# A change to a kernel

A Trainium2 kernel in Tile for eight cores. Each change is traced through the code before it is run; then its result is given, and at the end why.

## The inputs

From the reference program:

~~~python
kernel_name = 'mk_cond_seq_d2_seqx_r2_e56039'
~~~

The reference program's inputs, by name, type and shape, before any split over the cores:

~~~text
x: bfloat16 [8, 1024, 512]
cond_1024: bfloat16 [8, 512]
L0_cond_Wqkv: bfloat16 [512, 1536]
L0_cond_bqkv: bfloat16 [1536]
L0_cond_Wproj: bfloat16 [512, 512]
L0_cond_bproj: bfloat16 [512]
L0_cond_W1: bfloat16 [512, 2048]
L0_cond_b1: bfloat16 [2048]
L0_cond_W2: bfloat16 [2048, 512]
L0_cond_b2: bfloat16 [512]
L0_cond_Wt: bfloat16 [512, 3072]
L0_cond_bt: bfloat16 [3072]
L0_cond_g1: bfloat16 [512]
L0_cond_be1: bfloat16 [512]
L0_cond_g2: bfloat16 [512]
L0_cond_be2: bfloat16 [512]
L1_cond_w_proj: bfloat16 [1024, 512]
L1_cond_b_proj: bfloat16 [1024]
L1_cond_rms_weight: bfloat16 [512]
~~~

## The kernel

This version passes the check below.

~~~python
from collections import deque
import concourse.bass as bass
from concourse import mybir
from concourse.masks import make_identity
BF = mybir.dt.bfloat16
F32 = mybir.dt.float32
ALU = mybir.AluOpType
ACT = mybir.ActivationFunctionType
AX = mybir.AxisListType
CHUNKS = [(0, 256), (256, 256), (512, 128), (640, 128), (768, 128), (896, 128)]
SPLIT = 33
MAGIC = 12582912.0
EPS_Q = 1e-5
def input_shard_spec():
    return {
        "x": (("core_a", "core_b", "hbm"), None, None),
        "cond_1024": (("core_a", "core_b", "hbm"), None),
    }
def kernel(tc, ins, outs):
    nc = tc.nc
    out = outs[0]
    g = lambda n: ins["L0_cond_" + n]
    l1 = lambda n: ins["L1_cond_" + n]
    x_d = ins["x"][0]
    c_d = ins["cond_1024"]
    PE, SC, DV = mybir.EngineType.PE, mybir.EngineType.Activation, mybir.EngineType.DVE
    from contextlib import ExitStack
    es = ExitStack()
    with es:
        P = es.enter_context(tc.sbuf_pool(name="const", bufs=1))
        w2b = es.enter_context(tc.sbuf_pool(name="work2", bufs=2))
        w1b = es.enter_context(tc.sbuf_pool(name="work1", bufs=1))
        sm = es.enter_context(tc.sbuf_pool(name="small", bufs=4))
        U = es.enter_context(tc.sbuf_pool(name="union", bufs=1))
        KB = 1024
        O_WT, O_WQKV, O_HT, O_XB, O_XN, O_WPJ, O_WL = 0, 24 * KB, 36 * KB, 44 * KB, 52 * KB, 56 * KB, 60 * KB
        O_WQ = 68 * KB
        O_PT = 70 * KB
        def pt_tile():
            return U.tile([128, 2, 512], BF, name="pt", tag="pt", bufs=10, offset=O_PT)
        ps_s = es.enter_context(tc.psum_pool(name="ps_s", bufs=3))
        ps_o = es.enter_context(tc.psum_pool(name="ps_o", bufs=1))
        ps_d = es.enter_context(tc.psum_pool(name="ps_d", bufs=1))
        def stile():
            return ps_s.tile([128, 2, 512], F32, name="s", tag="s")
        rowc = P.tile([4, 128], BF, name="rowc")
        rows = P.tile([44, 128], BF, name="rows")
        rows2 = P.tile([36, 128], BF, name="rows2")
        R = {}
        def ld_rows(eng, tile_, base, name, ap, off, n):
            eng.dma_start(
                out=tile_[off : off + n, :], in_=ap.rearrange("(a p) -> a p", p=128)
            )
            R[name] = base + off
        xb = U.tile([128, 8, 512], BF, name="xb", offset=O_XB)
        x_t = x_d.rearrange("(t p) f -> p t f", p=128)
        wt = U.tile([128, 4, 3072], BF, name="wt", offset=O_WT)
        wt_t = g("Wt").rearrange("(k p) n -> p k n", p=128)
        wqkv = U.tile([128, 4, 1536], BF, name="wqkv", offset=O_WQKV)
        wqkv_t = g("Wqkv").rearrange("(k p) n -> p k n", p=128)
        nc.sync.dma_start(out=xb[:, 0:2, :], in_=x_t[:, 0:2, :])
        ld_rows(nc.scalar, rowc, 0, "c", c_d[0], 0, 4)
        nc.sync.dma_start(out=xb[:, 2:4, :], in_=x_t[:, 2:4, :])
        ld_rows(nc.scalar, rows, 4, "bqkv", g("bqkv"), 32, 12)
        ld_rows(nc.scalar, rows, 4, "bt", g("bt"), 0, 24)
        nc.sync.dma_start(out=wt[:, :, 0:1024], in_=wt_t[:, :, 0:1024])
        def ld_qk(c0):
            for o in (c0, 512 + c0):
                nc.sync.dma_start(out=wqkv[:, :, o : o + 256], in_=wqkv_t[:, :, o : o + 256])
        ld_qk(0)
        nc.sync.dma_start(out=wqkv[:, :, 1024:1536], in_=wqkv_t[:, :, 1024:1536])
        nc.sync.dma_start(out=xb[:, 4:6, :], in_=x_t[:, 4:6, :])
        nc.sync.dma_start(out=xb[:, 6:8, :], in_=x_t[:, 6:8, :])
        ld_qk(256)
        ld_rows(nc.sync, rows2, 48, "g2", g("g2"), 0, 4)
        ld_rows(nc.sync, rows2, 48, "be2", g("be2"), 4, 4)
        ld_rows(nc.sync, rows2, 48, "b1", g("b1"), 8, 16)
        ld_rows(nc.sync, rows2, 48, "bp1", l1("b_proj"), 24, 8)
        ld_rows(nc.sync, rows2, 48, "rmsw", l1("rms_weight"), 32, 4)
        nc.sync.dma_start(out=wt[:, :, 1024:2048], in_=wt_t[:, :, 1024:2048])
        nc.sync.dma_start(out=wt[:, :, 2048:3072], in_=wt_t[:, :, 2048:3072])
        wpj = U.tile([128, 4, 512], BF, name="wpj", offset=O_WPJ)
        nc.sync.dma_start(out=wpj[:], in_=g("Wproj").rearrange("(k p) n -> p k n", p=128))
        bcs = P.tile([128, 5, 512], BF, name="bcs")
        for i, ap in enumerate(
            [g("bt")[1024:1536], g("bt")[2560:3072], g("bproj"), g("b2"), c_d[0]]
        ):
            nc.sync.dma_start(out=bcs[:, i, :], in_=ap[0:512].partition_broadcast(128))
        wl = U.tile([128, 8, 512], BF, name="wl", offset=O_WL)
        nc.sync.dma_start(out=wl[:], in_=l1("w_proj").rearrange("(a p) n -> p a n", p=128))
        w1 = P.tile([128, 4, 2048], BF, name="w1")
        nc.sync.dma_start(out=w1[:], in_=g("W1").rearrange("(k p) n -> p k n", p=128))
        w2 = P.tile([128, 16, 512], BF, name="w2")
        nc.sync.dma_start(out=w2[:], in_=g("W2").rearrange("(k p) n -> p k n", p=128))
        idb = P.tile([128, 128], BF, name="idb")
        make_identity(nc, idb[:])
        ld_rows(nc.gpsimd, rows, 4, "g1", g("g1"), 24, 4)
        ld_rows(nc.gpsimd, rows, 4, "be1", g("be1"), 28, 4)
        idf = P.tile([128, 128], F32, name="idf")
        mhalf = P.tile([128, 8], F32, name="mhalf")
        nc.vector.memset(mhalf[:], -0.5)
        onesf = P.tile([128, 128], F32, name="onesf")
        nc.vector.memset(onesf[:], 1.0)
        vaug = P.tile([128, 8, 16, 33], BF, name="vaug")
        nc.vector.memset(vaug[:, :, :, 32:33], 1.0)
        with tc.manual_schedule(engines={PE, SC, DV}):
            cols = P.tile([128, 48], F32, name="cols")
            cols2 = P.tile([128, 36], F32, name="cols2")
            warm = U.tile([128, 512], BF, name="warm", offset=O_WQ)
            nc.vector.memset(warm[:], 0.0)
            wps_ = stile()
            def warmup(n):
                for _ in range(n):
                    nc.tensor.matmul(wps_[:, 0, :], warm[:, 0:128], warm[:], start=True, stop=True)
            mv0 = sm.tile([128, 4, 2], F32, name="mv0")
            def bn0(t):
                st = sm.tile([128, 6], F32, name="st", tag="st")
                nc.vector.bn_stats(st[:], xb[:, t, :])
                nc.vector.bn_aggr(mv0[:, t, :], st[:])
            ve0 = sm.tile([128, 4], F32, name="ve0")
            rs0 = sm.tile([128, 4], F32, name="rs0")
            def pow0(o):
                nc.vector.tensor_scalar(
                    ve0[:, o : o + 2], mv0[:, o : o + 2, 1], 1e-5, None, op0=ALU.add
                )
                nc.gpsimd.tensor_tensor(
                    rs0[:, o : o + 2], ve0[:, o : o + 2], mhalf[:, 0:2], op=ALU.pow
                )
            warmup(6)
            bn0(0)
            bn0(1)
            pow0(0)
            tps = stile()
            rps = tps[:, 0, :].bitcast(BF)
            nc.tensor.transpose(rps[:, 0:4], rowc[:, :], idb[0:4, 0:4])
            bn0(2)
            nc.vector.tensor_copy(cols[:, 0:4], rps[:, 0:4])
            bn0(3)
            def col(n, i=0, m=1):
                r = R[n] + i
                return cols[:, r : r + m] if r < 48 else cols2[:, r - 48 : r - 48 + m]
            th = sm.tile([128, 4], F32, name="th")
            nc.scalar.activation(th[:], col("c", 0, 4), ACT.Tanh, scale=0.5)
            sc1 = sm.tile([128, 4], F32, name="sc1")
            nc.vector.tensor_scalar(sc1[:], th[:], 0.5, 0.5, op0=ALU.mult, op1=ALU.add)
            sc = P.tile([128, 4], BF, name="sc")
            nc.vector.tensor_tensor(sc[:], sc1[:], col("c", 0, 4), op=ALU.mult)
            scb = U.tile([128, 4, 128], BF, name="scb", offset=O_WQ + KB)
            pow0(2)
            warmup(2)
            nc.tensor.transpose(rps[:, 4:48], rows[:, :], idb[0:44, 0:44])
            warmup(6)
            def tp_cols(ps, js):
                for n, j in enumerate(js):
                    for k in range(4):
                        nc.tensor.matmul(
                            ps[:, n : n + 1],
                            wt[:, k, j * 128 : (j + 1) * 128],
                            sc[:, k : k + 1],
                            start=(k == 0),
                            stop=(k == 3),
                        )
            def mod_pre(j0, nm):
                if nm in bt1s:
                    return bt1s[nm]
                bt1 = P.tile([128, 4], F32, name="bt1" + nm)
                nc.vector.tensor_scalar(bt1[:], col("bt", j0 + 4, 4), 1.0, None, op0=ALU.add)
                bt1s[nm] = bt1
                return bt1
            bt1s = {}
            def mod_coef(ps, j0, gn, bn, nm):
                bt1 = mod_pre(j0, nm)
                s1 = sm.tile([128, 4], F32, name="s1" + nm)
                nc.vector.tensor_tensor(s1[:], ps[:, 4:8], bt1[:], op=ALU.add)
                sh = sm.tile([128, 4], F32, name="sh" + nm)
                nc.vector.tensor_tensor(sh[:], ps[:, 0:4], col("bt", j0, 4), op=ALU.add)
                a = P.tile([128, 4], F32, name="a" + nm)
                nc.vector.tensor_tensor(a[:], s1[:], col(gn, 0, 4), op=ALU.mult)
                b = P.tile([128, 4], F32, name="b" + nm)
                nc.vector.tensor_tensor(b[:], s1[:], col(bn, 0, 4), op=ALU.mult)
                nc.vector.tensor_tensor(b[:], b[:], sh[:], op=ALU.add)
                return a, b
            tp1 = stile()[:, 0, :]
            tp_cols(tp1, range(0, 8))
            tail_mode = [False]
            def ln_stats(srcs, nm):
                n = len(srcs)
                mv = sm.tile([128, 4, 2], F32, name="mv" + nm, tag="mv")
                for i, s in enumerate(srcs):
                    st = sm.tile([128, 6], F32, name="st", tag="st")
                    nc.vector.bn_stats(st[:], s)
                    nc.vector.bn_aggr(mv[:, i, :], st[:])
                ve = sm.tile([128, 4], F32, name="ve" + nm, tag="ve")
                nc.vector.tensor_scalar(ve[:, 0:n], mv[:, 0:n, 1], 1e-5, None, op0=ALU.add)
                rs = sm.tile([128, 4], F32, name="rs" + nm, tag="rs")
                nc.gpsimd.tensor_tensor(rs[:, 0:n], ve[:, 0:n], mhalf[:, 0:n], op=ALU.pow)
                return mv, rs
            hT = U.tile([128, 4, 1024], BF, name="hT", offset=O_HT)
            qT = [P.tile([128, 1024], BF, name=f"qT{j}") for j in range(4)]
            kT = [P.tile([128, 1024], BF, name=f"kT{j}") for j in range(4)]
            xns = {}
            def ln1_norm(G, pr):
                if pr == 0:
                    xns[G] = U.tile([128, 4, 512], BF, name=f"xn{G}", offset=O_XN)
                xn = xns[G]
                ts = [4 * G + 2 * pr, 4 * G + 2 * pr + 1]
                if G == 0:
                    mv, rs = mv0, rs0
                else:
                    mv, rs = ln_stats([xb[:, t, :] for t in ts], f"g{G}{pr}")
                o = 2 * pr if G == 0 else 0
                for i, t in enumerate(ts):
                    nc.vector.tensor_scalar(
                        xn[:, 2 * pr + i, :], xb[:, t, :], mv[:, o + i, 0:1], rs[:, o + i : o + i + 1],
                        op0=ALU.subtract, op1=ALU.mult,
                    )
            def ln1_tr2(G):
                xn = xns[G]
                pb = stile()[:].rearrange("p a b -> p (a b)").bitcast(BF)
                for k in range(4):
                    for i in range(4):
                        nc.tensor.transpose(
                            pb[:, k * 512 + i * 128 : k * 512 + (i + 1) * 128],
                            xn[:, i, k * 128 : (k + 1) * 128], idb[:],
                        )
                def ev():
                    for k in range(4):
                        dst = hT[:, k, G * 512 : (G + 1) * 512]
                        src = pb[:, k * 512 : (k + 1) * 512]
                        if k % 2 == 0:
                            nc.vector.tensor_scalar(
                                dst, src, a1[:, k : k + 1], b1m[:, k : k + 1],
                                op0=ALU.mult, op1=ALU.add,
                            )
                        else:
                            nc.scalar.activation(
                                dst, src, ACT.Identity,
                                bias=b1m[:, k : k + 1], scale=a1[:, k : k + 1],
                            )
                return ev
            def ln1_tr(G):
                xn = xns[G]
                for kp in range(2):
                    s = stile()
                    for kk in range(2):
                        pb = s[:, kk, :].bitcast(BF)
                        for i in range(4):
                            nc.tensor.transpose(
                                pb[:, i * 128 : (i + 1) * 128],
                                xn[:, i, (kp * 2 + kk) * 128 : (kp * 2 + kk + 1) * 128], idb[:],
                            )
                    for kk in range(2):
                        k = kp * 2 + kk
                        pb = s[:, kk, :].bitcast(BF)
                        dst = hT[:, k, G * 512 : (G + 1) * 512]
                        if kk == 0:
                            nc.vector.tensor_scalar(
                                dst, pb[:, 0:512], a1[:, k : k + 1], b1m[:, k : k + 1],
                                op0=ALU.mult, op1=ALU.add,
                            )
                        else:
                            nc.scalar.activation(
                                dst, pb[:, 0:512], ACT.Identity,
                                bias=b1m[:, k : k + 1], scale=a1[:, k : k + 1],
                            )
            def dps():
                return ps_d.tile([128, 512], F32, name="d", tag="d")
            def qk_mm(ps, ft, G):
                for k in range(4):
                    nc.tensor.matmul(
                        ps, wqkv[:, k, ft * 128 : (ft + 1) * 128],
                        hT[:, k, G * 512 : (G + 1) * 512], start=(k == 0), stop=(k == 3),
                    )
            def qk_ev(dst, ps, ft, G, act=False):
                if act:
                    nc.scalar.activation(
                        dst[:, G * 512 : (G + 1) * 512], ps, ACT.Identity, bias=col("bqkv", ft)
                    )
                else:
                    nc.vector.tensor_scalar(
                        dst[:, G * 512 : (G + 1) * 512], ps, col("bqkv", ft), None, op0=ALU.add
                    )
            def qk_proj(dst, ft, G):
                ps = dps()[:]
                qk_mm(ps, ft, G)
                qk_ev(dst, ps, ft, G)
            def qk_pair(j, G, act=False):
                s = stile()
                qk_mm(s[:, 0, :], 4 + j, G)
                qk_mm(s[:, 1, :], j, G)
                qk_ev(kT[j], s[:, 0, :], 4 + j, G)
                qk_ev(qT[j], s[:, 1, :], j, G, act)
            def qk_pair_post(j, G, qact):
                s = stile()
                qk_mm(s[:, 0, :], 4 + j, G)
                qk_mm(s[:, 1, :], j, G)
                def ev():
                    qk_ev(kT[j], s[:, 0, :], 4 + j, G, True)
                    qk_ev(qT[j], s[:, 1, :], j, G, qact)
                return ev
            def v_mm(ps, t):
                for k in range(4):
                    nc.tensor.matmul(
                        ps, hT[:, k, t * 128 : (t + 1) * 128], wqkv[:, k, 1024:1536],
                        start=(k == 0), stop=(k == 3),
                    )
            def v_ev(ps, t):
                nc.vector.tensor_copy(
                    vaug[:, t, :, 0:32], ps.rearrange("p (h d) -> p h d", d=32)
                )
            def v_proj(t):
                ps = dps()[:]
                v_mm(ps, t)
                v_ev(ps, t)
            def v_pair(t):
                s = stile()
                for i in range(2):
                    v_mm(s[:, i, :], t + i)
                for i in range(2):
                    v_ev(s[:, i, :], t + i)
            ln1_norm(0, 0)
            nc.vector.tensor_copy(cols[:, 4:48], rps[:, 4:48])
            mod_pre(0, "m1")
            ln1_norm(0, 1)
            a1, b1m = mod_coef(tp1, 0, "g1", "be1", "m1")
            ln1_tr(0)
            qk_pair(0, 0, act=True)
            nc.vector.tensor_copy(idf[:], idb[:])
            nc.vector.tensor_copy(scb[:], sc[:].unsqueeze(2).to_broadcast([128, 4, 128]))
            ln1_norm(1, 0)
            ln1_norm(1, 1)
        with tc.manual_schedule(engines={PE, SC}):
            xr = P.tile([128, 8, 512], F32, name="xr")
            rw = P.tile([128, 2, 512], F32, name="rw")
            wrow, srow = (rw[:, i, :] for i in range(2))
            gb = P.tile([128, 2, 512], BF, name="gb")
            gate1, gate2 = (gb[:, i, :] for i in range(2))
            r1 = P.tile([128, 2, 512], BF, name="r1")
            wps = P.tile([128, 4, 512], BF, name="wps")
            b1c = P.tile([128, 16], F32, name="b1c")
            w2s = w2
            a2b = {}
            def f_rows2():
                ps = dps()
                pb = ps[:].bitcast(BF)
                nc.tensor.transpose(pb[:, 0:36], rows2[0:36, :], idb[0:36, 0:36])
                nc.vector.tensor_copy(cols2[:], pb[:, 0:36])
            def f_mod2():
                ps = dps()
                tp_cols(ps, range(12, 20))
                a2, b2 = mod_coef(ps, 12, "g2", "be2", "m2")
                b2b = P.tile([128, 4], BF, name="b2b")
                nc.vector.tensor_copy(b2b[:], b2[:])
                a2b["a2"], a2b["b2b"] = a2, b2b
            def f_w1bias(c, then=None):
                ps = dps()
                fs = slice(8 * c, 8 * c + 8)
                for f in range(8 * c, 8 * c + 8):
                    for k in range(4):
                        nc.tensor.matmul(
                            ps[:, f : f + 1], w1[:, k, f * 128 : (f + 1) * 128],
                            a2b["b2b"][:, k : k + 1], start=(k == 0), stop=(k == 3),
                        )
                if then is not None:
                    then(ps[:, 16:17])
                nc.vector.tensor_tensor(
                    b1c[:, fs], ps[:, fs], col("b1", 8 * c, 8), op=ALU.add
                )
                for k in range(4):
                    cs = w1[:, k, 1024 * c : 1024 * c + 1024]
                    side.appendleft((0, lambda k=k, cs=cs: nc.vector.tensor_scalar(
                        cs, cs, a2b["a2"][:, k : k + 1], None, op0=ALU.mult
                    )))
            def f_gate(dst, c0, bi):
                def f():
                    ps = dps()
                    for k in range(4):
                        nc.tensor.matmul(
                            ps[:], scb[:, k, :], wt[:, k, c0 : c0 + 512],
                            start=(k == 0), stop=(k == 3),
                        )
                    nc.vector.tensor_tensor(dst, ps[:], bcs[:, bi, :], op=ALU.add)
                return f
            bvb = P.tile([128, 4, 128], BF, name="bvb")
            def f_bv():
                nc.vector.tensor_copy(
                    bvb[:], col("bqkv", 8, 4).unsqueeze(2).to_broadcast([128, 4, 128])
                )
                ps = dps()
                for k in range(4):
                    nc.tensor.matmul(
                        ps[:], bvb[:, k, :], wpj[:, k, :], start=(k == 0), stop=(k == 3)
                    )
                rt = w2b.tile([128, 512], BF, name="rt", tag="wq2")
                nc.vector.tensor_tensor(rt[:], ps[:], bcs[:, 2, :], op=ALU.add)
                nc.vector.tensor_tensor(r1[:, 0, :], rt[:], gate1, op=ALU.mult)
                for t in range(8):
                    f_xr(t)
                for k in range(4):
                    nc.vector.tensor_tensor(wps[:, k, :], wpj[:, k, :], gate1, op=ALU.mult)
                nc.gpsimd.tensor_tensor(r1[:, 1, :], bcs[:, 3, :], gate2, op=ALU.mult)
            def f_xr(t):
                nc.gpsimd.tensor_tensor(xr[:, t, :], xb[:, t, :], r1[:, 0, :], op=ALU.add)
            def f_w2s(k0):
                nc.vector.tensor_tensor(
                    w2s[:, k0 : k0 + 2, :], w2[:, k0 : k0 + 2, :],
                    gate2.unsqueeze(1).to_broadcast([128, 2, 512]), op=ALU.mult,
                )
            def f_w2p(k):
                nc.gpsimd.tensor_tensor(w2s[:, k, :], w2[:, k, :], gate2, op=ALU.mult)
            def f_l1_a():
                cb = bcs[:, 4, :]
                am = sm.tile([128, 1], F32, name="am")
                nc.vector.tensor_reduce(
                    am[:], cb, axis=AX.X, op=ALU.max, apply_absolute_value=True
                )
                nc.vector.tensor_scalar(am[:], am[:], EPS_Q, None, op0=ALU.max)
                ivs = P.tile([128, 1], F32, name="ivs")
                nc.vector.tensor_scalar(ivs[:], am[:], 1.0 / 127.0, None, op0=ALU.mult)
                scl = P.tile([128, 1], F32, name="scl")
                nc.vector.reciprocal(scl[:], am[:])
                nc.vector.tensor_scalar(scl[:], scl[:], 127.0, None, op0=ALU.mult)
                cf = w1b.tile([128, 512], F32, name="cf", tag="cbt")
                nc.vector.tensor_scalar(cf[:], cb, scl[:], MAGIC, op0=ALU.mult, op1=ALU.add)
                nc.vector.tensor_scalar(
                    cf[:], cf[:], MAGIC + 127.0, MAGIC - 128.0, op0=ALU.min, op1=ALU.max
                )
                cq = U.tile([128, 512], BF, name="cq", offset=O_WQ)
                nc.vector.tensor_scalar(cq[:], cf[:], -MAGIC, None, op0=ALU.add)
                rsum = P.tile([128, 8], F32, name="rsum")
                a2b["cq"], a2b["rsum"], a2b["ivs"] = cq, rsum, ivs
            def f_l1_s(a):
                jk = w2b.tile([128, 512], BF, name="jk", tag="jk")
                nc.scalar.activation(
                    jk[:], wl[:, a, :], ACT.Abs, accum_out=a2b["rsum"][:, a : a + 1]
                )
            def f_l1_b(ps):
                rs1 = sm.tile([128, 1], F32, name="rs1")
                nc.vector.tensor_reduce(rs1[:], a2b["rsum"][:], axis=AX.X, op=ALU.add)
                nc.tensor.matmul(ps, onesf[:], rs1[:], start=True, stop=True)
                mean = P.tile([128, 1], F32, name="mean")
                nc.vector.tensor_scalar(
                    mean[:], ps, 1.0 / (1024 * 512), EPS_Q, op0=ALU.mult, op1=ALU.max
                )
                hi = P.tile([128, 2], F32, name="hi")
                nc.vector.tensor_scalar(hi[:, 0:1], mean[:], 0.5, None, op0=ALU.mult)
                nc.vector.tensor_scalar(hi[:, 1:2], mean[:], -0.5, None, op0=ALU.mult)
                emb = P.tile([128, 2, 8], F32, name="emb2")
                a2b["emb2"], a2b["mean"], a2b["hi"] = emb, mean, hi
            def f_l1_q(a, i):
                t3 = w2b.tile([128, 512], BF, name="wq3", tag="wq3")
                nc.vector.scalar_tensor_tensor(
                    t3[:], wl[:, a, :], a2b["hi"][:, i : i + 1], a2b["cq"][:],
                    op0=ALU.is_lt if i else ALU.is_gt, op1=ALU.mult,
                    accum_out=a2b["emb2"][:, i, a : a + 1],
                )
            def f_l1_c():
                emb = P.tile([128, 8], F32, name="emb")
                a2b["emb"] = emb
                e2 = a2b["emb2"]
                nc.vector.tensor_tensor(emb[:], e2[:, 0, :], e2[:, 1, :], op=ALU.subtract)
                nc.vector.tensor_scalar(
                    emb[:], emb[:], a2b["mean"][:], a2b["ivs"][:], op0=ALU.mult, op1=ALU.mult
                )
                nc.vector.tensor_tensor(emb[:], emb[:], col("bp1", 0, 8), op=ALU.add)
                wc = P.tile([128, 4], F32, name="wc")
                nc.vector.tensor_scalar(wc[:], emb[:, 0:4], 1.0, None, op0=ALU.add)
                nc.vector.tensor_tensor(wc[:], wc[:], col("rmsw", 0, 4), op=ALU.mult)
                a2b["wc"] = wc
            def f_l1_d(which):
                src = a2b["wc"][:, 0:4] if which == 0 else a2b["emb"][:, 4:8]
                cbt = w1b.tile([128, 4, 128], F32, name="cbt", tag="cbt")
                nc.vector.tensor_copy(cbt[:], src.unsqueeze(2).to_broadcast([128, 4, 128]))
                ps = dps()
                for k in range(4):
                    nc.tensor.matmul(
                        ps[:, k * 128 : (k + 1) * 128], cbt[:, k, :], idf[:],
                        start=True, stop=True,
                    )
                nc.vector.tensor_copy(wrow if which == 0 else srow, ps[:])
            chains = []
            def qt_pair(j):
                s = stile()
                for i in range(2):
                    qk_mm(s[:, i, :], j + i, 1)
                for i in range(2):
                    qk_ev(qT[j + i], s[:, i, :], j + i, 1)
            pre = {
                0: lambda: qk_pair_post(1, 0, True),
                1: lambda: v_pair(0),
                2: lambda: ln1_tr2(1),
                3: lambda: v_pair(4),
                4: lambda: v_pair(6),
                5: lambda: qk_pair_post(2, 0, False),
                6: lambda: qk_pair_post(3, 0, False),
            }
            def l1_fin():
                f_l1_c()
                f_l1_d(0)
            at = {
                0: lambda: v_proj(2),
                1: lambda: v_proj(3),
                2: lambda: qk_proj(kT[0], 4, 1),
                3: lambda: qk_proj(kT[1], 5, 1),
                4: f_rows2,
                5: lambda: qk_proj(kT[2], 6, 1),
                6: lambda: qk_proj(kT[3], 7, 1),
                7: f_mod2,
                8: f_gate(gate1, 1024, 0),
                9: f_gate(gate2, 2560, 1),
                10: f_bv,
                11: lambda: f_w1bias(0),
                12: lambda: qk_proj(qT[0], 0, 1),
                13: lambda: f_w1bias(1, f_l1_b),
                14: lambda: qk_proj(qT[1], 1, 1),
                15: lambda: qk_proj(qT[2], 2, 1),
                16: lambda: qk_proj(qT[3], 3, 1),
            }
            side = deque()
            actq = deque()
            side.append((4, f_l1_a))
            for a in range(8):
                actq.append((5, lambda a=a: f_l1_s(a)))
            for k0 in range(0, 8, 2):
                side.append((12, lambda k0=k0: f_w2s(k0)))
            for a in range(8):
                for i in range(2):
                    side.append((15, lambda a=a, i=i: f_l1_q(a, i)))
            side.append((15, f_l1_c))
            poolq = deque(range(8, 16))
            cond2 = deque([lambda: f_l1_d(0), lambda: f_l1_d(1)])
            def run_need(p):
                if p in pre:
                    return pre.pop(p)()
            def take_side(p):
                if side and p >= side[0][0]:
                    side.popleft()[1]()
            def slot(p):
                if p >= 11 and poolq:
                    f_w2p(poolq.popleft())
                hold = [c for c in chains if c["st"].get("held")]
                if hold:
                    hold[0]["q"].popleft()[2]()
                    hold[0]["p"] = p
                    take_side(p)
                    return
                if p in at:
                    at.pop(p)()
                    take_side(p)
                    return
                if p > 15 and not side and cond2:
                    cond2.popleft()()
                    return
                for ch in sorted(eligible(), key=lambda c: c["q"][0][0] not in ("ot", "proj", "h2")):
                    q = ch["q"]
                    if p >= mlp_from and q[0][0] != "burst" and p >= q[0][1] + ch["p"]:
                        q.popleft()[2]()
                        ch["p"] = p
                        take_side(p)
                        return
                for _ in range(3):
                    take_side(p)
            def eligible():
                r = []
                for i, ch in enumerate(chains):
                    if ch["q"] and not any(
                        c["q"] for c in chains[: i - 1 if ch["small"] else i]
                        if c["small"] == ch["small"]
                    ):
                        r.append(ch)
                return r
            def burst_chain(p):
                if any(c["st"].get("held") for c in chains):
                    return None
                for ch in eligible():
                    if ch["q"][0][0] == "burst" and p >= ch["p"] + ch["q"][0][1] and p > w2_ready:
                        return ch
                return None
            def l1_done():
                while side:
                    side.popleft()[1]()
                while cond2:
                    cond2.popleft()()
            mlp_from, w2_ready = 18, 19
            deferred = []
            def flush():
                d = list(deferred)
                deferred.clear()
                for f in d:
                    f()
            ev_tiles = {}
            tail_cc = []
            def ev_tile(tk):
                return U.tile(
                    [128, 8, 512], BF, name=f"every_{tk}",
                    offset=O_PT + (tk - 6) * 8 * KB if tk >= 6 else O_WT + (tk % 2) * 8 * KB,
                )
            def send(cc, recv, dst, src):
                inc = cc.remote_dma_broadcast_einops(
                    dst[:], src[:], remote_sem=recv, repeat="R p f -> S p R f"
                )
                cc.wait_inc(recv, inc, acquire=[dst[:]])
            def bcast(dst, src):
                if tail_cc:
                    send(tail_cc[0], tail_cc.pop(1), dst, src)
                    return
                with tc.collective(
                    replica_groups=[list(range(8))], shared_outs=[dst[:]], sems=1
                ) as cc:
                    send(cc, cc.sems[0], dst, src)
            def mlp_chunk(ci, p0, last):
                q0, Q = CHUNKS[ci]
                nq = Q // 128
                on = on_tiles[ci]
                t0 = q0 // 128
                st = {"u": 0}
                small = Q == 128
                nsm = ci % 2
                x1 = U.tile(
                    [128, nq, 512], F32, name=f"x1_{ci}",
                    offset=O_HT + ((4 + 2 * nsm) * KB if small else 0),
                )
                o_x1b = (4, 10)[nsm] if small else (ci % 2) * 6
                x1b = U.tile([128, nq, 512], F32, name=f"x1b_{ci}", offset=O_XB + o_x1b * KB)
                onT = U.tile(
                    [128, 4, Q], BF, name=f"onT_{ci}", offset=O_WPJ + ((2 + nsm) * KB if small else 0)
                )
                if small:
                    o_s = (O_WT + 22 * KB, O_WT + 20 * KB)[nsm]
                    xn2 = U.tile([128, nq, 512], BF, name=f"xn2_{ci}", offset=o_s)
                    h2T = U.tile([128, 4, Q], BF, name=f"h2T_{ci}", offset=o_s + KB)
                    o_h = (O_WQKV + 8 * KB, O_WT + 16 * KB)[nsm]
                else:
                    xn2 = w1b.tile([128, 2, 512], BF, name="xn2", tag="xn2")
                    h2T = w1b.tile([128, 4, 256], BF, name="h2T", tag="h2T")
                    o_h = O_WQKV
                h1 = U.tile([128, 16, Q], BF, name=f"h1_{ci}", offset=o_h)
                gT = h1
                def f_ot():
                    ps = dps()
                    pb = ps[:].bitcast(BF)
                    for k in range(4):
                        for qs in range(nq):
                            nc.tensor.transpose(
                                pb[:, k * Q + qs * 128 : k * Q + (qs + 1) * 128],
                                on[:, qs, k * 128 : (k + 1) * 128], idb[:],
                            )
                    nc.vector.tensor_copy(
                        onT[:, :, 0:Q], pb[:, 0 : 4 * Q].rearrange("p (k q) -> p k q", k=4)
                    )
                def f_proj(qs):
                    ps = dps()
                    for k in range(4):
                        nc.tensor.matmul(
                            ps[:], onT[:, k, qs * 128 : (qs + 1) * 128], wps[:, k, :],
                            start=(k == 0), stop=(k == 3),
                        )
                    nc.vector.tensor_tensor(x1[:, qs, :], ps[:], xr[:, t0 + qs, :], op=ALU.add)
                    mv, rs = ln_stats([x1[:, qs, :]], f"c{ci}{qs}")
                    deferred.append(
                        lambda: nc.vector.tensor_scalar(
                            xn2[:, qs, :], x1[:, qs, :], mv[:, 0, 0:1], rs[:, 0:1],
                            op0=ALU.subtract, op1=ALU.mult,
                        )
                    )
                def f_h2():
                    for i in range(nq):
                        (nc.vector if tail_mode[0] else nc.gpsimd).tensor_tensor(x1b[:, i, :], x1[:, i, :], r1[:, 1, :], op=ALU.add)
                    ps = dps()
                    pb = ps[:].bitcast(BF)
                    for k in range(4):
                        for i in range(nq):
                            nc.tensor.transpose(
                                pb[:, k * Q + i * 128 : k * Q + (i + 1) * 128],
                                xn2[:, i, k * 128 : (k + 1) * 128], idb[:],
                            )
                    nc.vector.tensor_copy(
                        h2T[:, :, 0:Q], pb[:, 0 : 4 * Q].rearrange("p (k q) -> p k q", k=4)
                    )
                fpu = 512 // Q
                def w1_mm(ps, u):
                    for i in range(fpu):
                        f = u * fpu + i
                        for k in range(4):
                            nc.tensor.matmul(
                                ps[:, i * Q : (i + 1) * Q], w1[:, k, f * 128 : (f + 1) * 128],
                                h2T[:, k, 0:Q], start=(k == 0), stop=(k == 3),
                            )
                def w1_ev(ps, u):
                    nc.vector.tensor_tensor(
                        h1[:, u * fpu : (u + 1) * fpu, 0:Q],
                        ps.rearrange("p (f q) -> p f q", q=Q),
                        b1c[:, u * fpu : (u + 1) * fpu].unsqueeze(2).to_broadcast([128, fpu, Q]),
                        op=ALU.add,
                    )
                def f_w1(u):
                    st["u"] = u + 1
                    ps = dps()[:]
                    w1_mm(ps, u)
                    w1_ev(ps, u)
                def w1_pair(u):
                    s = stile()
                    for i in range(2):
                        w1_mm(s[:, i, :], u + i)
                    for i in range(2):
                        w1_ev(s[:, i, :], u + i)
                nu = 16 // fpu
                half = nu - 2 if nu == 8 else nu // 2
                hf = half * fpu
                def f_gelu(hh):
                    fs = slice(hf, 16) if hh else slice(0, hf)
                    nc.scalar.activation(gT[:, fs, 0:Q], h1[:, fs, 0:Q], ACT.Gelu)
                def f_burst(qk_next):
                    f_gelu(0)
                    for u in range(half, nu, 2):
                        w1_pair(u)
                    f_gelu(1)
                    r = qk_next()
                    f_w2h(0, 0)
                    f_w2h(0, 1)
                    return r
                def f_w2h(qs, part):
                    st["held"] = part == 0
                    if part == 0:
                        st["d"] = dps()[:]
                    for k in range(part * 8, part * 8 + 8):
                        nc.tensor.matmul(
                            st["d"], gT[:, k, qs * 128 : (qs + 1) * 128], w2s[:, k, :],
                            start=(k == 0), stop=(k == 15),
                        )
                    if part == 1:
                        st["n"] = qs + 1
                        f_fin([qs], st["d"])
                def t_gelu(u, n):
                    nc.scalar.activation(
                        gT[:, u * fpu : (u + n) * fpu, 0:Q], h1[:, u * fpu : (u + n) * fpu, 0:Q], ACT.Gelu
                    )
                def t_w1(u):
                    w1_pair(u)
                    t_gelu(u, 1)
                    t_gelu(u + 1, 1)
                def t_w1s(u):
                    f_w1(u)
                    t_gelu(u, 1)
                def t_w2(part):
                    if part == 0:
                        st["s"] = stile()
                    f_w2(part)
                def tail_items(q):
                    r = []
                    for it in q:
                        if it[0] == "ot":
                            r.append((it[2], 0.5, 0.9))
                        elif it[0] == "proj":
                            r.append((it[2], 1.1, 2.9))
                        elif it[0] == "h2":
                            r.append((it[2], 0.5, 0.9))
                        elif it[0] == "burst":
                            u = st["u"]
                            if u:
                                r.append((lambda u=u: t_gelu(0, u), 0.0, 0.0))
                            if u % 2:
                                r.append((lambda u=u: t_w1s(u), 1.1, 0.0))
                                u += 1
                            for v in range(u, nu, 2):
                                r.append((lambda v=v: t_w1(v), 2.2, 2.6 if v + 2 >= nu else 0.0))
                            for part in range(4):
                                r.append((lambda part=part: t_w2(part), 1.1 * nq, 0.0))
                            break
                        elif it[0] == "w2":
                            r.append((it[2], 2.1, 0.0))
                    return r
                def f_w2(part):
                    for qs in range(nq):
                        f_w2q(qs, part)
                    if part == 3:
                        f_fin(range(nq))
                def f_w2q(qs, part):
                    ps = st["s"][:, qs, :]
                    for k in range(part * 4, part * 4 + 4):
                        nc.tensor.matmul(
                            ps, gT[:, k, qs * 128 : (qs + 1) * 128], w2s[:, k, :],
                            start=(k == 0), stop=(k == 15),
                        )
                def f_fin(qr, dsrc=None):
                    if not last:
                        l1_done()
                    ms = sm.tile([128, 2], F32, name="ms", tag="ms")
                    x2s = []
                    for n, qs in enumerate(qr):
                        tk = t0 + qs
                        x2 = U.tile([128, 512], F32, name=f"x2_{tk}", offset=O_WL + (tk % 2) * 2 * KB)
                        x2s.append(x2)
                        nc.vector.tensor_tensor(x2[:], st["s"][:, qs, :] if dsrc is None else dsrc, x1b[:, qs, :], op=ALU.add)
                    for n, qs in enumerate(qr):
                        jk = w2b.tile([128, 512], BF, name="jk", tag="jk")
                        nc.vector.scalar_tensor_tensor(
                            jk[:], x2s[n][:], 1.0 / 512.0, x2s[n][:], op0=ALU.mult, op1=ALU.mult,
                            accum_out=ms[:, n : n + 1],
                        )
                    nc.vector.tensor_scalar(ms[:, 0:len(qr)], ms[:, 0:len(qr)], 1e-6, None, op0=ALU.add)
                    inv = sm.tile([128, 2], F32, name="inv", tag="inv")
                    nc.gpsimd.tensor_tensor(inv[:, 0:len(qr)], ms[:, 0:len(qr)], mhalf[:, 0:len(qr)], op=ALU.pow)
                    deferred.append(lambda: f_fin2(qr, x2s, inv))
                def f_fin2(qr, x2s, inv):
                    ys = []
                    for n, qs in enumerate(qr):
                        tk = t0 + qs
                        y = U.tile([128, 512], F32, name=f"y_{tk}", offset=O_WL + 4 * KB + (tk % 2) * 2 * KB)
                        ys.append(y)
                        nc.vector.scalar_tensor_tensor(
                            y[:], x2s[n][:], inv[:, n : n + 1], wrow, op0=ALU.mult, op1=ALU.mult
                        )
                    for n, qs in enumerate(qr):
                        tk = t0 + qs
                        yo = U.tile([128, 512], BF, name=f"yo_{tk}", offset=O_WQ + (tk % 2) * KB)
                        (nc.vector if tail_mode[0] else nc.gpsimd).tensor_tensor(
                            yo[:], ys[n][:], srow, op=ALU.add
                        )
                        every = ev_tiles.pop(tk) if tk in ev_tiles else ev_tile(tk)
                        bcast(every, yo)
                        nc.sync.dma_start(
                            out=out[:, tk * 128 : tk * 128 + 128, :].rearrange("r p f -> p r f"), in_=every[:]
                        )
                q = deque()
                q.append(("ot", p0 + 1, f_ot))
                for qs in range(nq):
                    q.append(("proj", 1, lambda qs=qs: f_proj(qs)))
                q.append(("h2", 3 if ci == 0 else 2, f_h2))
                for u in range(half):
                    q.append(("w1", 1, lambda u=u: f_w1(u)))
                q.append(("burst", 1, f_burst))
                for qs in range(1, nq):
                    for part in range(2):
                        q.append(("w2", 1, lambda qs=qs, part=part: f_w2h(qs, part)))
                chains.append({"q": q, "st": st, "t0": t0, "nq": nq, "ci": ci, "small": small, "p": 0, "tail": tail_items})
            periods = []
            for ci, (q0, Q) in enumerate(CHUNKS):
                kpb = max(1, 512 // Q)
                for j in range(4):
                    for kb in range(8 // kpb):
                        periods.append((ci, j, kb, kpb))
            av_order = list(periods)
            periods[2:8] = [periods[i] for i in (4, 5, 2, 3, 6, 7)]
            on_tiles = {}
            o_ps = {}
            SCALE = 32.0**-0.5
            def emit_qk(p):
                ci, j, kb, kpb = periods[p]
                q0, Q = CHUNKS[ci]
                res = [stile(), stile()]
                for i in range(kpb):
                    kt = kb * kpb + i
                    for h in range(4):
                        nc.tensor.matmul(
                            res[h // 2][:, h % 2, i * Q : (i + 1) * Q],
                            kT[j][32 * h : 32 * h + 32, kt * 128 : (kt + 1) * 128],
                            qT[j][32 * h : 32 * h + 32, q0 : q0 + Q],
                            start=True, stop=True,
                        )
                return res
            def emit_exp(p, ss):
                ci, j, kb, kpb = periods[p]
                q0, Q = CHUNKS[ci]
                W = Q * kpb
                res = []
                for s in ss:
                    pt = pt_tile()
                    nc.scalar.activation(pt[:, :, 0:W], s[:, :, 0:W], ACT.Exp, scale=SCALE)
                    res.append(pt)
                return res
            def emit_av(p, key, pts):
                ci, j, kb, kpb = key
                q0, Q = CHUNKS[ci]
                nq = Q // 128
                if kb == 0:
                    o_ps["t"] = ps_o.tile([128, 2, 4, 33], F32, name="o", tag="o")
                o = o_ps["t"]
                for i in range(kpb):
                    kt = kb * kpb + i
                    for qs in range(nq):
                        for h in range(4):
                            nc.tensor.matmul(
                                o[:, qs, h, :],
                                pts[h // 2][:, h % 2, i * Q + qs * 128 : i * Q + (qs + 1) * 128],
                                vaug[:, kt, 4 * j + h, :],
                                start=(kt == 0 and qs == 0 and h == 0), stop=(kt == 7),
                                skip_group_check=True,
                            )
                if kb == 8 // kpb - 1:
                    if j == 0:
                        on_tiles[ci] = P.tile([128, CHUNKS[ci][1] // 128, 512], BF, name=f"on_{ci}")
                    on = on_tiles[ci]
                    rec = sm.tile([128, 2, 4], F32, name="rec", tag="rec")
                    nc.vector.reciprocal(rec[:, 0:nq, :], o[:, 0:nq, :, 32])
                    nc.vector.tensor_tensor(
                        on[:, 0:nq, j * 128 : (j + 1) * 128].rearrange("p q (h d) -> p q h d", d=32),
                        o[:, 0:nq, :, 0:32],
                        rec[:, 0:nq, :].unsqueeze(3).to_broadcast([128, nq, 4, 32]),
                        op=ALU.mult,
                    )
                    if j == 3:
                        mlp_chunk(ci, p + 1, ci == len(CHUNKS) - 1)
            NP = len(periods)
            ss = emit_qk(0)
            done = {}
            nav = 0
            def avs(p, upto, limit):
                nonlocal nav
                n = 0
                while nav < NP and n < limit and av_order[nav] in done and done[av_order[nav]][0] <= upto:
                    emit_av(p, av_order[nav], done.pop(av_order[nav])[1])
                    nav += 1
                    n += 1
            def run_periods(lo, hi):
                nonlocal ss
                for p in range(lo, hi):
                    bc = burst_chain(p)
                    if bc is not None:
                        pts = emit_exp(p, ss)
                        done[periods[p]] = (p, pts)
                        avs(p, p - 1, 2)
                        flush()
                        bc["p"] = p
                        ss = bc["q"].popleft()[2](lambda: emit_qk(p + 1) if p + 1 < NP else None)
                        continue
                    post = run_need(p)
                    nss = emit_qk(p + 1) if p + 1 < NP else None
                    pts = emit_exp(p, ss)
                    done[periods[p]] = (p, pts)
                    if post is not None:
                        post()
                    if actq and p >= actq[0][0]:
                        actq.popleft()[1]()
                    avs(p, p - 1, 1)
                    old = list(deferred)
                    deferred.clear()
                    slot(p)
                    avs(p, p - 1, 1)
                    for f in old:
                        f()
                    ss = nss
            run_periods(0, SPLIT)
        with tc.manual_schedule(engines={PE, SC, DV}):
            run_periods(SPLIT, NP)
            avs(NP, NP, NP)
            now = 0.0
            l1_done()
            flush()
            tail_mode[0] = True
            tails = [[0.0, deque(ch["tail"](ch["q"]))] for ch in chains if ch["q"]]
            left = [ch for ch in chains if ch["q"]]
            tks = [ch["t0"] + n for ch in left for n in range(ch["st"].get("n", 0), ch["nq"])]
            for tk in tks:
                ev_tiles[tk] = ev_tile(tk)
            outs_t = [ev_tiles[tk] for tk in tks]
        with (
            tc.manual_schedule(engines={PE, SC, DV, mybir.EngineType.Pool}),
            tc.collective(
                replica_groups=[list(range(8))], shared_outs=[e[:] for e in outs_t], sems=len(outs_t)
            ) as cc,
        ):
            if True:
                tail_cc.append(cc)
                tail_cc.extend(cc.sems)
                prev_t = None
                while any(t[1] for t in tails):
                    live = [t for t in tails if t[1]]
                    rdy = [t for t in live if t[0] <= now]
                    lead = [t for t in rdy if t[1][0][2] > 0.5]
                    t = lead[0] if lead else rdy[0] if rdy else min(live, key=lambda t: t[0])
                    now = max(now, t[0])
                    fn, cost, lat = t[1].popleft()
                    if t is prev_t:
                        flush()
                    d = list(deferred)
                    deferred.clear()
                    fn()
                    for f in d:
                        f()
                    prev_t = t
                    now += cost
                    t[0] = now + lat
                flush()
~~~

## The check

Each version is built for the chip and then run in the instruction-level simulator with its race detector on. The run must end, and the outputs must be finite and agree with the reference within bounds. A version can fail by a data race, a semaphore race, a deadlock, NaN or inf, wrong values, a read of memory that it has not written, or a refusal by the build. The simulator fills memory that was never written with NaN and refuses most reads of bytes that still belong to an earlier tile. Tile gives a tile its slot at its first write; tiles of one tag take their slots in the order in which the code first writes them, while other ready work may be reordered; a deadlock over slots is found when the kernel is built.

## Change 1, to the kernel above

~~~diff
--- before.py
+++ after.py
@@ -550,6 +550,7 @@
                     return
                 if p > 15 and not side and cond2:
                     cond2.popleft()()
+                    release()
                     return
                 for ch in sorted(eligible(), key=lambda c: c["q"][0][0] not in ("ot", "proj", "h2")):
                     q = ch["q"]
@@ -576,11 +577,17 @@
                     if ch["q"][0][0] == "burst" and p >= ch["p"] + ch["q"][0][1] and p > w2_ready:
                         return ch
                 return None
+            held_fin = []
+            def release():
+                if not cond2 and not side:
+                    deferred.extend(held_fin)
+                    held_fin.clear()
             def l1_done():
                 while side:
                     side.popleft()[1]()
                 while cond2:
                     cond2.popleft()()
+                release()
             mlp_from, w2_ready = 18, 19
             deferred = []
             def flush():
@@ -783,7 +790,7 @@
                             start=(k == 0), stop=(k == 15),
                         )
                 def f_fin(qr, dsrc=None):
-                    if not last:
+                    if t0 + qr[0] > 1 and not last:
                         l1_done()
                     ms = sm.tile([128, 2], F32, name="ms", tag="ms")
                     x2s = []
@@ -801,7 +808,7 @@
                     nc.vector.tensor_scalar(ms[:, 0:len(qr)], ms[:, 0:len(qr)], 1e-6, None, op0=ALU.add)
                     inv = sm.tile([128, 2], F32, name="inv", tag="inv")
                     nc.gpsimd.tensor_tensor(inv[:, 0:len(qr)], ms[:, 0:len(qr)], mhalf[:, 0:len(qr)], op=ALU.pow)
-                    deferred.append(lambda: f_fin2(qr, x2s, inv))
+                    (held_fin if side or cond2 else deferred).append(lambda: f_fin2(qr, x2s, inv))
                 def f_fin2(qr, x2s, inv):
                     ys = []
                     for n, qs in enumerate(qr):
@@ -811,6 +818,17 @@
                         nc.vector.scalar_tensor_tensor(
                             y[:], x2s[n][:], inv[:, n : n + 1], wrow, op0=ALU.mult, op1=ALU.mult
                         )
+                    if tail_mode[0] and t0 + qr[-1] == 7:
+                        for h in range(2):
+                            hs = slice(256 * h, 256 * h + 256)
+                            yo = U.tile([128, 256], BF, name=f"yo_7_{h}", offset=O_WQ + KB + h * 512)
+                            nc.vector.tensor_tensor(yo[:], ys[-1][:, hs], srow[:, hs], op=ALU.add)
+                            every = ev_tiles.pop((7, h))
+                            bcast(every, yo)
+                            nc.sync.dma_start(
+                                out=out[:, 896:1024, hs].rearrange("r p f -> p r f"), in_=every[:]
+                            )
+                        return
                     for n, qs in enumerate(qr):
                         tk = t0 + qs
                         yo = U.tile([128, 512], BF, name=f"yo_{tk}", offset=O_WQ + (tk % 2) * KB)
@@ -951,9 +969,13 @@
             tails = [[0.0, deque(ch["tail"](ch["q"]))] for ch in chains if ch["q"]]
             left = [ch for ch in chains if ch["q"]]
             tks = [ch["t0"] + n for ch in left for n in range(ch["st"].get("n", 0), ch["nq"])]
-            for tk in tks:
+            for tk in tks[:-1]:
                 ev_tiles[tk] = ev_tile(tk)
-            outs_t = [ev_tiles[tk] for tk in tks]
+            for h in range(2):
+                ev_tiles[(7, h)] = U.tile(
+                    [128, 8, 256], BF, name=f"every_7_{h}", offset=O_PT + (8 + 4 * h) * KB
+                )
+            outs_t = [ev_tiles[tk] for tk in tks[:-1]] + [ev_tiles[(7, h)] for h in range(2)]
         with (
             tc.manual_schedule(engines={PE, SC, DV, mybir.EngineType.Pool}),
             tc.collective(
~~~

### Trace

1. The hunks in order.
- `slot`: adds `release()` after a `cond2` pop.
- `held_fin` and `release()` are new Python lists and closures. `l1_done` ends with `release()`.
- `f_fin`: `l1_done()` is skipped when `t0 + qr[0] <= 1`, that is for tiles 0 and 1. This touches `x2_0` and `x2_1` at `O_WL`, and `wl`.
- `f_fin`: the closure for `f_fin2` goes to `held_fin` while `side` or `cond2` holds work.
- `f_fin2`: tile 7 in the tail goes out as two 256-column halves, with `yo_7_h`, two sends and two stores.
- Tail setup: `every_7_0` and `every_7_1` replace `every_7`; `outs_t` and `sems` grow by one.

2. Names. `release` reads `deferred`, which is assigned below it but before any call. `held_fin` exists before `mlp_chunk` first runs. Nothing is unbound.

3. When does `f_fin` first run, and what is in `side` then? `side` starts with 1 `f_l1_a`, 4 `f_w2s`, 16 `f_l1_q` and 1 `f_l1_c`. `f_l1_a` goes at p=4. `f_w1bias` at p=11 and p=13 each puts 4 scalings in front. One pop per slot from 11 to 16 takes 6 of those 8. At p=17 the chain waits for `mlp_from` 18, so three pops run: 2 scalings and one `f_w2s`. That leaves 3+16+1 = 20.

4. Chunk 0 has 16 periods, and its last AV is emitted at p=16, so `ot` has threshold 18. p=18 `ot` leaves 19; p=19 and 20 `proj` leave 17. `h2` needs 20+3, so p=21 and 22 take three each, leaving 11. `h2` at 23 leaves 10; six `w1` at 24..29 leave 4. The burst runs at p=30 and calls `f_w2h(0, 1)`, hence `f_fin([0])`. Still pending are `f_l1_q(6,1)`, `f_l1_q(7,0)`, `f_l1_q(7,1)`, `f_l1_c` and both `cond2` items.

5. Does `x2_0` destroy bytes of `wl` still to be read? `wl` is 8 KiB at 60 KiB, 1 KiB for each `a`. `x2_0` covers a=0,1 and `x2_1` covers a=2,3. The pending reads are a=6 and a=7, so no value is overwritten. `y_0` and `y_1` cover a=4..7 but sit in `f_fin2`, which is held. Values are safe byte for byte.

6. The slot is another matter: `x2_0` takes its space at its first write, which must wait for the release of `wl`, and that follows every reader of `wl`, the later-emitted ones included. At p=31 `f_w2h(1,0)` runs and `f_l1_q(6,1)` is popped. At p=32 the held chain runs `f_w2h(1,1)`, then `f_fin([1])`, then `f_l1_q(7,0)` is popped. At p=33 no chain is ready (chunk 1's `ot` needs 34), so `f_l1_q(7,1)` and `f_l1_c` are popped.

7. Does that close a cycle? `ps_d` has one buffer, so the `dps()` of `f_w2h(1,0)` waits for the read of the first PSUM tile by `x2_0`. TensorE runs in written order and stops there until the `x2_0` add is done. That add waits for the three `f_l1_q`. These need `wl`, loaded by a DMA, and `hi`, `cq`, `emb2` and the two `wq3` buffers, all from VectorE or from TensorE work at p=13. None needs a matmul from p=31 on. Through the data, no cycle.

8. The order on VectorE remains. p=30..32 lie in the block `engines={PE, SC}`, where VectorE is free, so `f_l1_q(6,1)` and `(7,0)` may go before the stalled add. `f_l1_q(7,1)` is at p=33, in the block that also fixes `DV`. Which VectorE instructions precede it inside that block? At p=33 `emit_av` handles (2,0,0), with `kb == 0` and `8 // kpb - 1 == 1`, so no normalisation; `old` is empty since tile 1's closure is held. It is the first VectorE instruction of that block, so within the block nothing blocked stands in front.

9. Would the block order its first VectorE instruction after all the free VectorE work of the earlier block? If so, `x2_0` would wait on `f_l1_q(7,1)` and that on `x2_0`: a deadlock at build. No printed line states such an edge; the entry behaviour of `manual_schedule` is left out. On the printed lines the instruction is ready and can be placed early, so this stays a real risk without being shown.

10. Are the held closures always let go, with `wrow` and `srow` written first? At p=34 `not side and cond2` gives `f_l1_d(0)`; at p=35 `f_l1_d(1)`, then `release()` with both lists empty. `f_fin2` for tiles 0 and 1 runs as `old` at p=36, after both rows are emitted. `yo_0` lies over `cq`, whose last reader is emitted at p=33.

11. Can `x2_2` be written before `x2_0` is read? Chunk 1's chain starts at p=34 at the earliest and needs `ot`, two `proj`, `h2`, six `w1` and then the burst, so its `f_fin` comes well after p=36. `ms` and `inv` rotate over 4 buffers, and only two of `inv` are held. Closed.

12. `f_l1_d` takes `dps()` at p=34 and 35. Is a chain holding an open accumulation there? `held` became False at p=32 in part 1, and the `slot` returns after the pop. The single PSUM buffer is released by each copy. Closed.

13. Tail halves. `[128, 8, 256]` bf16 is 4 KiB; the offsets `O_PT` + 8 KiB and + 12 KiB fill what `every_7` filled. `yo_7_h` is 512 bytes at `O_WQ` + 1 KiB + 512h, ending at 70 KiB where `O_PT` begins. No overlap; each half's VectorE operands are SBUF slices of 256 columns.

14. Keys and semaphores. Chunk 5 gets its chain from the final AVs and always enters `left`, so `tks[-1]` is 7 and `tks[:-1]` drops only it. Its tail `f_fin(range(1))` gives `t0 + qr[-1] == 7`. Each remaining tile sends once and tile 7 twice, which equals `len(outs_t)`; each send pops its own semaphore, so no wait can be met by another half's increments.

15. Output. `out[:, 896:1024, hs]` rearranged matches `[128, 8, 256]`, and the halves write disjoint columns. Each store follows its `wait_inc` with `acquire`. A run of 512 bytes meets the line-rate minimum. The early `return` skips no other tile, since chunk 5 has `nq` 1.

16. Weighing. The only serious place is `x2_0` taking space in `wl` before `f_l1_q(7,1)` is emitted, across the block boundary. It is closed as far as printed by step 8: that read is the first VectorE instruction of its block and needs nothing from the stalled work. A build-time deadlock is the main alternative. Everything else closes, so a pass is forecast with modest confidence.

Verdict before the run: it passes the check (chance of passing: 54 in 100).

### Result

The version deadlocked.

~~~text
concourse.bass_interp.DeadlockException: Deadlock detected!
Tile x1b_5_3713 (needed by I-3860, InstTensorTensor from kernel.py::675) is waiting for a slot of tag 'offset=55296 bytes=2048 bufs=1 align_bytes=32' of pool 'union' (bufs=1); all of that tag's slots are held by x1b_3_2788.
If the tiles on a line above must be live at the same time, raise bufs= for their tag or give some of them another tag.
If tiles on the same bytes must be live at the same time, give one of them other bytes, for example with offset= or a larger ring window.
Core 0, ins I-3866, InstTensorCopy from kernel.py::684 deadlocked waiting for instruction I-3860, InstTensorTensor from kernel.py::675 to start in instruction I-3866
Core 0, ins I-3886, InstTensorTensor from kernel.py::801 deadlocked waiting for instruction I-3866, InstTensorCopy from kernel.py::684 to start in instruction I-3886
Core 0, ins I-3888, InstTensorScalarPtr from kernel.py::804 deadlocked waiting for instruction I-3886, InstTensorTensor from kernel.py::801 to complete in instruction I-3888
Core 0, ins I-3889, InstTensorScalarPtr from kernel.py::808 deadlocked waiting for instruction I-3888, InstTensorScalarPtr from kernel.py::804 to complete in instruction I-3889
Core 0, ins I-3891, InstTensorTensor from kernel.py::810 deadlocked waiting for instruction I-3889, InstTensorScalarPtr from kernel.py::808 to complete in instruction I-3891
Core 0, ins I-3898, InstTensorScalarPtr from kernel.py::818 deadlocked waiting for instruction I-3886, InstTensorTensor from kernel.py::801 to complete in instruction I-3898
Core 0, ins I-3898, InstTensorScalarPtr from kernel.py::818 deadlocked waiting for instruction I-3891, InstTensorTensor from kernel.py::810 to complete in instruction I-3898
Core 0, ins I-3898, InstTensorScalarPtr from kernel.py::818 deadlocked waiting for instruction I-3889, InstTensorScalarPtr from kernel.py::808 to start in instruction I-3898
[cut]
~~~

## Trying a fix

The message, cut at its end, has x1b_5 (I-3860, line 675, `f_h2`) waiting for byte 55296 = 54 KiB, `O_XB` + 10 KiB, held by x1b_3. Both have `nsm` 1. VectorE keeps written order, so the likely last reader of x1b_3, chunk 3's `f_fin` add, stands behind. In `slot`, skipping `l1_done()` leaves both `cond2` items to periods 34 and 35, where `return` denies chunk 1 its `ot` and first `proj`. Its burst slips from 48 to 50, chunk 2's from 56 to 58, and chunk 3's from 61 past 63. The tail then mixes chunks 3, 4 and 5 without the order of `eligible()`. Chunk 3 must end inside the periods. Dropping this `return` restores that; reserving other bytes would only hide the slip. No other slot is taken so.

~~~diff
--- before.py
+++ after.py
@@ -552,5 +552,4 @@
                     cond2.popleft()()
                     release()
-                    return
                 for ch in sorted(eligible(), key=lambda c: c["q"][0][0] not in ("ot", "proj", "h2")):
                     q = ch["q"]
~~~

Chunk 1 again takes `ot` at 34, and chunk 3 bursts at 61, so only chunks 4 and 5 reach the tail, with three outputs. Periods 34 and 35 now hold two users of `ps_d`, one after the other; each `f_l1_d` copies out before the next write. The held closures still run at 36, after both rows. Untested risks are the split tile 7 and the changed VectorE order; no slot wait for x2_0 appears in the message. Chance of passing: 77 in 100.

The patched version passed the check.

The run shows that the wait is gone; that the chains no longer slip follows from counting the slots. The patched version was not run on a chip. The patch cures the fault and gives up nothing the change set out to do. "Chunk 3 must end inside the periods" is too strong: applying the order of `eligible()` in the tail loop, another place to mend, would also keep chunk 5 behind chunk 3. The patch leaves that loop as it was, without such a guard. "No other slot is taken so" is too broad: `at` returns too, but only through p=16, before `mlp_from`, and so does the branch for a held chain, which the change did not touch.

## Why change 1 failed

The rule under "The check" decides: a tile takes its slot at its first write, so where an earlier tile holds the tag's only slot (bufs=1), on an engine kept in written order that write must not stand ahead of the earlier tile's last read. The tail prefers latencies above 0.5 and, by its costs, writes chunk 5's `h2` before any `t_w2` of chunk 3. Before the change `l1_done()` at p=30 emptied `cond2`, so just chains 4 and 5 met there.

On a chip. The build stops while the instructions are being ordered, so no program exists and nothing reaches a chip.

The trace in hindsight. What step 12 states is true, but it closed too soon. It examined `dps()` at p=34 and 35 and saw that `slot` returns, but treated only PSUM as at stake; the two lost MLP slots were never carried on to p=63. Step 14 noted that chunk 5 "always enters `left`" without asking which other chains do. No step visited the tail loop `live = [t for t in tails if t[1]]` or the offsets shared by chunks 3 and 5. Running the tail's costs from `tail_items` would have shown the order.

The counts of steps 3 and 4 hold. Step 11's p=34 is only a bound; by the `cond2` pops the chain starts at p=36 in the failing version. The risk kept in step 9, `x2_0` against the late `f_l1_q`, was no fault: the patched version keeps those lines and that order and passes. In step 16 "The only serious place" and "Everything else closes" were false: the build did deadlock, but over `x1b_5` in the tail, not over `x2_0`.

To carry over. When a change moves work into scheduling slots, count the slots to the last period and list which chains remain for the tail. Then check that buffers which alternate by `ci % 2` are never claimed by a third live chain ahead of the first chain's last read on an in-order engine.
